# A change to a kernel

A Trainium2 kernel in raw Bass. Each change is traced through the code before it is run; then its result is given, and at the end why.

## The inputs

From the reference program:

~~~python
kernel_name = 'mk_flamingo_gated_d4_seqx_r4_c07a69'
~~~

The reference program's inputs, by name, type and shape:

~~~text
x: float32 [32, 112, 256]
ctx_1024: float32 [32, 375, 256]
mask_BxS2_bk0: bool [32, 375]
mask_BxSxS2_fk0: float32 [32, 112, 375]
mask_BxS2_bf1: bool [32, 375]
mask_BxSxS2_ik1: int32 [32, 112, 375]
g_xattn: float32 [4]
g_ffn: float32 [4]
L0_xattn_Wq: float32 [256, 256]
L0_xattn_bq: float32 [256]
L0_xattn_Wk: float32 [256, 256]
L0_xattn_bk: float32 [256]
L0_xattn_Wo: float32 [256, 256]
L0_xattn_bo: float32 [256]
L0_ffn_Wr: float32 [256, 8]
L0_ffn_norm_w: float32 [8, 256]
L0_ffn_Wg: float32 [8, 256, 512]
L0_ffn_Wu: float32 [8, 256, 512]
L0_ffn_Wd: float32 [8, 512, 256]
L0_ffn_f_norm: float32 [256]
L0_ffn_fWg: float32 [256, 128]
L0_ffn_fWu: float32 [256, 128]
L0_ffn_fWd: float32 [128, 256]
L1_ffn_ew: float32 [6, 3]
L1_ffn_act_w: float32 [6]
L1_ffn_We: float32 [20, 256, 256]
L1_ffn_be: float32 [20, 256]
L1_ffn_Wq: float32 [6, 256, 256]
L1_ffn_Wk: float32 [6, 256, 256]
L1_ffn_Wv: float32 [6, 256, 256]
L1_ffn_Wo: float32 [6, 256, 256]
L1_ffn_ln_g: float32 [256]
L1_ffn_ln_b: float32 [256]
L2_xattn_Wq: float32 [256, 256]
L2_xattn_bq: float32 [256]
L2_xattn_Wk: float32 [256, 256]
L2_xattn_bk: float32 [256]
L2_xattn_Wv: float32 [256, 256]
L2_xattn_bv: float32 [256]
L2_xattn_Wo: float32 [256, 256]
L2_xattn_bo: float32 [256]
L2_ffn_ternary_weight: int32 [256, 256]
L2_ffn_bias: float32 [256]
L2_ffn_act_scale: float32 []
L3_xattn_gamma: float32 [256]
L3_xattn_beta: float32 [256]
L3_ffn_router_w: float32 [8, 256]
L3_ffn_router_b: float32 [8]
L3_ffn_expert_weights: float32 [8, 256, 256]
~~~

## The kernel

This version passes the check below. Parts that the changes do not touch are left out, as marked.

~~~python
import concourse.bass as bass
from concourse import mybir
from contextlib import contextmanager
from itertools import count as counter
F32 = mybir.dt.float32
U32 = mybir.dt.uint32
I32 = mybir.dt.int32
U8 = mybir.dt.uint8
ALU = mybir.AluOpType
ACT = mybir.ActivationFunctionType
AX = mybir.AxisListType
B, S, D, L = 32, 112, 256, 375
P = 128
DC = D // P
# ... lines 15 to 26 left out
def sb(nc, name, shape, dtype):
    return nc.alloc_sbuf_tensor(f"{name}_{next(SERIAL)}", shape, dtype)
# ... lines 29 to 56 left out
def opening_loads(k, w, o, sp):
    def load_x(j):
        sp.dma_start(k.x_sb[:, 2 * j:2 * j + 2, :], k.inputs["x"][:, 2 * j:2 * j + 2, :]).then_inc(k.x_loaded[j], 16)
    def load_ctx_t(j):
        sp.dma_start(w.ctx_t[:, j, :, :], k.ctx_t_dram[j]).then_inc(w.ctx_t_loaded[j], 16)
# ... lines 62 to 80 left out
def opening_constants(k, w, o, s, pool):
# ... lines 82 to 85 left out
    pool.memset(k.half[:, :], 0.5)
# ... lines 87 to 107 left out
def opening_vectors(k, w, o, s, dve, query_bias):
    def norm(j):
        dve.tensor_scalar(w.xn[:, j, :], batch(k.x_sb, j), w.mean_var[:, j, 0:1], w.rstd[:, j:j + 1], ALU.subtract, ALU.mult).then_inc(s["normed"], 1)
# ... lines 111 to 118 left out
    for j in range(2):
        norm(j)
    dve.wait_ge(o.s["product_ready"], 1)
    dve.tensor_scalar(w.a0[:, :, :], k.ps[:, o.PRODUCT:o.PRODUCT + 2, 0:D], -1.0, None, ALU.mult).then_inc(o.s["a_copied"], 1)
    dve.wait_ge(o.s["columns_ready"], 1)
    dve.tensor_scalar(w.c0[:, :], k.ps[:, o.COLUMNS, 0:DC], -1.0, None, ALU.mult).then_inc(o.s["columns_copied"], 1)
    dve.tensor_scalar(w.wqk, k.ps[0:S, o.BIAS, D:2 * D], -1.0, None, ALU.mult).then_inc(o.s["columns_copied"], 1)
    dve.tensor_scalar(w.bqbk[:, :], k.ps[0:S, o.BIAS, 0:1], -1.0, None, ALU.mult).then_inc(o.s["columns_copied"], 1)
    for j in range(2, 4):
        norm(j)
    dve.wait_ge(o.s["columns_copied"], 3)
    dve.wait_ge(s["normed"], 4)
    for j in range(4):
        query_bias(j)
# ... lines 133 to 135 left out
def opening_products(k, o, pe):
# ... lines 137 to 150 left out
        pe.matmul(k.ps[0:S, o.BIAS, 0:1], k.ones[:, 0:S], o.bqk[:, c:c + 1], start=c == 0, stop=c == DC - 1)
    for c in range(DC):
        mm = pe.matmul(k.ps[0:S, o.BIAS, D:2 * D], o.bk[:, c:c + 1].broadcast_to([P, S]), o.wq[:, c, :], start=c == 0, stop=c == DC - 1)
# ... lines 154 to 160 stand in the diff
        w.a0 = sb(nc, "a0", [P, DC, D], F32)
        w.wo_t = sb(nc, "wo_t", [P, DC, D], F32)
        w.c0 = sb(nc, "c0", [P, DC], F32)
        w.bqbk = sb(nc, "bqbk", [S, 1], F32)
        w.gbo = sb(nc, "gbo", [S, D], F32)
        w.ctx_t = sb(nc, "ctx_t", [P, CT, DC, L], F32)
        w.wo_loaded = sem(nc, "wo_loaded")
        w.ctx_t_loaded = [sem(nc, f"ctx_t{j}_loaded") for j in range(CT)]
        stats = w.stats = sb(nc, "stats", [S, B, 6], F32)
        mean_var = w.mean_var = sb(nc, "mean_var", [S, B, 2], F32)
# ... lines 171 to 178 stand in the diff
        probs = sb(nc, "probs", [S, LAG, L], F32)
        neg_top = sb(nc, "neg_top", [S, LAG], F32)
# ... lines 181 to 184 left out
        XNT, Q, SCORE, PT, ATT, OUT = 0, 1, 2, 4, 5, 6
        TOKENS, ROUTED = 10, 3 * G
        XT = 256
        LOGITS, PLACES = (k.ps[0:S, ATT, 256 + i * G * E:256 + (i + 1) * G * E] for i in range(2))
        GROUP = 4
        fill = k.queue.rearrange("(n p r) d -> n p (r d)", n=k.zero_dmas, p=P)
        names = ("stats_done mean_done eps_added rstd_done normed bias_added xn_transposed xn_t_copied q_done q_copied qbk_done mask_copied masks_done "
                 "scores_done logits_done probs_done probs_transposed probs_t_copied att_done att_copied out_done inv_done gain_done residual_done")
        s = {n: sem(nc, n) for n in names.split()}
        o = Fields()
        opening_storage(k, o)
# ... lines 196 to 202 stand in the diff
                opening_loads(k, w, o, sp)
                sp.wait_ge(o.s["zeros_ready"], 1)
                for j in range(CT, B):
                    sp.wait_ge(s["scores_done"], j - CT + 1)
                    sp.dma_start(w.ctx_t[:, j % CT, :, :], k.ctx_t_dram[j]).then_inc(w.ctx_t_loaded[j % CT], 16)
                    if j == 2 * CT:
# ... lines 209 to 212 left out
                    if 2 * CT < j <= 2 * CT + E:
                        sp.dma_start(m.norm[:, j - 2 * CT - 1, :], (k.inputs["L0_ffn_norm_w"][j - 2 * CT - 1])).then_inc(m.s["norms_loaded"], 16)
                    if j == CT:
# ... lines 216 to 218 left out
                    for n in range(2 * (j - CT - 1), min(2 * (j - CT), k.zero_dmas)):
                        if j > CT:
# ... lines 221 to 224 left out
            def _(pool):
                def norm_scale(g):
                    cut = slice(g * GROUP, (g + 1) * GROUP)
                    pool.wait_ge(s["mean_done"], (g + 1) * GROUP)
                    pool.tensor_scalar(var_eps[:, cut], mean_var[:, cut, 1], LN_EPS, None, ALU.add).then_inc(s["eps_added"], 1)
                    pool.wait_ge(s["eps_added"], g + 1)
                    pool.tensor_tensor(rstd[:, cut], var_eps[:, cut], k.neg_half[0:S, 0:GROUP], ALU.pow).then_inc(s["rstd_done"], 1)
                def copy_mask(j):
# ... lines 233 to 236 left out
                    pool.tensor_copy(mask_f[:, j % 2, :], w.pad[0:S, j * L:(j + 1) * L]).then_inc(s["mask_copied"], 1)
# ... lines 238 to 244 left out
                def add_bias(j):
# ... lines 246 to 248 left out
                    pool.wait_ge(s["normed"], j + 1)
                    pool.tensor_tensor(x, x, w.gbo[:, :], ALU.add).then_inc(s["bias_added"], 1)
                def scatter(j):
                    g, turn = divmod(j - 20, G)
# ... lines 253 to 259 left out
                masks(0)
                norm_scale(1)
# ... lines 262 to 268 stand in the diff
                        pool.iota(m.base_i[:, :], pattern=[[CAPACITY, E]], base=0, channel_multiplier=0).then_inc(m.s["iota_ready"], 1)
                    add_bias(j)
                    if j + 1 < B:
                        masks(j + 1)
                    n, turn = divmod(j - 8, HB)
# ... lines 274 to 280 left out
                token_half_scales(k, m, pool, GH * LAST)
# ... lines 282 to 287 left out
            def _(dve):
                def statistics(j):
                    if GROUP <= j < 2 * NB and j % 2 == 0:
# ... lines 291 to 296 left out
                def norm(j):
                    dve.wait_ge(s["rstd_done"], j // GROUP + 1)
                    dve.wait_ge(s["mean_done"], j + 1)
                    if j >= XR:
                        dve.wait_ge(s["xn_transposed"], j - XR + 1)
                    dve.tensor_scalar(xn[:, j % XR, :], batch(k.x_sb, j), mean_var[:, j, 0:1], rstd[:, j:j + 1], ALU.subtract, ALU.mult).then_inc(s["normed"], 1)
                def query_bias(j):
                    if j >= 2:
                        dve.wait_ge(s["qbk_done"], j - 1)
                    dve.tensor_tensor_reduce(out=weighted[:, j % 2, :], in0=xn[:, j % XR, :], in1=w.wqk, scale=1.0, scalar=w.bqbk[:, :],
                                             op0=ALU.mult, op1=ALU.add, accum_out=qbk[:, j:j + 1]).then_inc(s["qbk_done"], 1)
                def mask_scores(j):
                    u, v = j % 2, j % LAG
                    dve.wait_ge(s["scores_done"], j + 1)
# ... lines 311 to 313 left out
                    dve.tensor_tensor_reduce(out=probs[:, v, :], in0=k.ps[0:S, SCORE + u, 0:L], in1=add[:, u, :], scale=1.0, scalar=BIG,
# ... lines 315 to 333 left out
                opening_vectors(k, w, o, s, dve, query_bias)
                for j in range(B + LAG + 1):
                    if j == 0:
                        for i in range(GROUP, 2 * GROUP):
# ... lines 338 to 349 left out
                        token_rows(k, m, t, dve, g, PLACES)
                    if j < B:
                        mask_scores(j)
                    if 0 <= j - LAG + 1 < B:
                        row_gain(j - LAG + 1)
                    if j + XR < B:
                        norm(j + XR)
                        dve.wait_ge(s["normed"], j + XR + 1)
                        query_bias(j + XR)
                    for i in range(2 * GROUP if j == 0 else j + AHEAD, min(j + AHEAD + 1, B)):
                        statistics(i)
                    if 0 <= j - LAG - 1:
                        out_statistics(j - LAG - 1)
                        out_mean(j - LAG - 1)
# ... lines 364 to 367 left out
                    g, turn = divmod(j - 22, G)
# ... lines 369 to 379 left out
                            dve.tensor_scalar(m.fwg[:, c, :], m.fwg[:, c, :], m.f_norm[:, c:c + 1], None, ALU.mult).then_inc(m.s["gate_scaled"], 1)
                shared_vectors(k, m, t, q, dve, PLACES)
# ... lines 382 to 401 stand in the diff
                    act.wait_ge(s["logits_done"], j + 1)
                    act.activation(probs[:, v, :], probs[:, v, :], ACT.Exp, bias=neg_top[:, v:v + 1], scale=-1.0,
                                   accum_out=row_sum[:, j:j + 1]).then_inc(s["probs_done"], 1)
                def copy_probs_t(j):
# ... lines 406 to 409 left out
                    act.activation(probs_t[:, u, :, :], k.ps[0:KR, PT, 0:KC * S].rearrange("p (c q) -> p c q", c=KC), ACT.Copy).then_inc(s["probs_t_copied"], 1)
                def copy_att(j):
                    u = j % 2
                    act.wait_ge(s["att_done"], j + 1)
                    if j >= 2:
                        act.wait_ge(s["out_done"], j - 1)
# ... lines 416 to 440 stand in the diff
                        copy_probs_t(j - 2)
                    if j < B:
# ... lines 443 to 447 left out
                    if j == 20:
                        act.wait_ge(m.s["shared_loaded"], 80)
                        for c in range(DC):
                            act.activation(m.fwu[:, c, :], m.fwu[:, c, :], ACT.Copy, scale=m.f_norm[:, c:c + 1]).then_inc(m.s["up_scaled"], 1)
                shared_scalars(k, t, q, act)
            @block.tensor
            def _(pe):
                def transpose_xn(j):
                    pe.wait_ge(s["normed"], j + 1)
                    if j:
                        pe.wait_ge(s["xn_t_copied"], j)
# ... lines 459 to 484 stand in the diff
                    pe.wait_ge(s["probs_done"], j + 1)
                    if j:
                        pe.wait_ge(s["probs_t_copied"], j)
                    for r in range(KC):
                        mm = pe.transpose(k.ps[0:KR, PT, r * S:(r + 1) * S], probs[:, j % LAG, r * KR:(r + 1) * KR], k.ident[0:S, 0:S])
# ... lines 490 to 496 stand in the diff
                        mm = pe.transpose(k.ps[:, XNT, XT + c * S:XT + (c + 1) * S], t.xr[b // G][:, b % G, c * P:(c + 1) * P], k.ident[0:S, 0:S])
                    mm.then_inc(t.s["transposed"], 1)
                def token_logits(b):
                    g, i = divmod(b, G)
                    n, at = divmod(b, HB)
                    pe.wait_ge(s["att_copied"], b + TOKENS - 2)
# ... lines 503 to 524 left out
                def project_out(j):
# ... lines 526 to 529 left out
                    if j >= 2:
                        pe.wait_ge(s["residual_done"], j - 1)
                    for c in range(DC):
# ... lines 533 to 548 stand in the diff
                        project_out(j - 3)
                    if j < B:
                        scores(j)
# ... lines 552 to 556 left out
                    if 0 <= j - TOKENS < ROUTED:
                        token_logits(j - TOKENS)
# ... lines 559 to 589 left out
def first_routed_norm(k, r, act, j):
    act.wait_ge(r.shifts_done, 1)
    act.activation(r.xn[:, j, :], batch(k.x_sb, j), ACT.Identity, bias=r.shift[:, j:j + 1], scale=r.rstd[:, j:j + 1]).then_inc(r.normed, 1)
def routed_transpose(k, r, pe, j):
    pe.wait_ge(r.normed, j + 1)
# ... lines 595 to 597 left out
        mm = pe.transpose(k.ps[:, R_XT + j % 2, a * S:(a + 1) * S], r.xn[:, j % NB, a * P:(a + 1) * P], k.ident[0:S, 0:S])
    mm.then_inc(r.transposed, 1)
def routed_copy(k, r, act, j):
    act.wait_ge(r.transposed, j + 1)
    act.activation(r.xn_t[:, :, j * S:(j + 1) * S], k.ps[:, R_XT + j % 2, 0:DC * S].rearrange("p (a t) -> p a t", a=DC), ACT.Copy).then_inc(r.xt_copied, 1)
def routed_logits(k, r, pe, t):
# ... lines 604 to 606 left out
    for c in range(DC):
        mm = pe.matmul(k.ps[:, R_LOGITS, t * E3:(t + 1) * E3], r.xn_t[:, c, t * P:(t + 1) * P], r.rw_t[:, c, :], start=c == 0, stop=c == DC - 1)
    mm.then_inc(r.logits_done, 1)
def routed_pieces(j):
    first = j * S
    out = []
    while first < (j + 1) * S:
        t, p = divmod(first, P)
# ... lines 615 to 621 left out
def routed_storage(k, r):
# ... lines 623 to 637 left out
    r.xn_t = sb(nc, "xn_t", [P, DC, B * S], F32)
    r.means_negated = sem(nc, "means_negated")
    r.shifts_done = sem(nc, "shifts_done")
    r.normed = sem(nc, "normed")
# ... lines 642 to 652 left out
MASKED_CT, MASKED_MR = 4, 3
def masked_storage(k, e):
    nc = k.nc
    e.mask_in = sb(nc, "mask_in", [S, MASKED_MR, 2, L], I32)
    e.ctx_t = sb(nc, "ctx_t", [P, MASKED_CT, DC, L], F32)
    e.gamma = sb(nc, "gamma", [S, D], F32)
    e.beta = sb(nc, "beta", [S, D], F32)
    e.ctx_t_loaded = [sem(nc, f"ctx_t{j}_loaded") for j in range(MASKED_CT)]
# ... lines 661 to 671 left out
def load_masked_ctx_t(k, e, sp, j):
    sp.dma_start(e.ctx_t[:, j % MASKED_CT, :, :], k.ctx_t_dram[j]).then_inc(e.ctx_t_loaded[j % MASKED_CT], 16)
# ... lines 674 to 683 left out
def masked_attention(k, r, e):
# ... lines 685 to 688 left out
    CT, MR, LAG, XR, AHEAD = MASKED_CT, MASKED_MR, 3, 4, 10
    with stage(nc):
        xn = sb(nc, "xn", [S, XR, D], F32)
        xn_t = sb(nc, "xn_t", [P, 2, DC, S], F32)
# ... lines 693 to 701 left out
        mask_in, ctx_t, gamma, beta = e.mask_in, e.ctx_t, e.gamma, e.beta
# ... lines 703 to 706 left out
        XNT, SCORE, PT, OUT = 0, 2, 4, 6
        GROUP = 4
# ... lines 709 to 713 left out
        with nc.Block() as block:
            @block.sync
            def _(sp):
                for j in range(CT, B):
                    sp.wait_ge(s["scores_done"], j - CT + 1)
# ... lines 719 to 728 left out
            def _(pool):
                def add_beta(j):
# ... lines 731 to 733 left out
                    pool.wait_ge(s["normed"], j + 1)
# ... lines 735 to 761 left out
            def _(dve):
                def norm(j):
                    dve.wait_ge(e.s["rstd_done"], j // GROUP + 1)
                    dve.wait_ge(e.s["mean_done"], j + 1)
                    if j >= XR:
                        dve.wait_ge(s["xn_transposed"], j - XR + 1)
                    dve.tensor_scalar(xn[:, j % XR, :], batch(k.x_sb, j), e.mean_var[:, j, 0:1], e.rstd[:, j:j + 1], ALU.subtract, ALU.mult).then_inc(s["normed"], 1)
                def mask_scores(j):
                    u, v = j % 2, j % LAG
                    dve.wait_ge(s["scores_done"], j + 1)
# ... lines 772 to 774 left out
                    dve.scalar_tensor_tensor(kept[:, u, :], add[:, u, :], 0.0, k.ps[0:S, SCORE + u, 0:L], ALU.is_equal, ALU.mult).then_inc(s["kept_done"], 1)
# ... lines 776 to 825 left out
            def _(act):
                def add_mask(j):
# ... lines 828 to 833 left out
                    act.activation(add[:, u, :], size[:, u, :], ACT.Relu, bias=masked[:, :], scale=-MASKED).then_inc(s["add_done"], 1)
                def copy_xn(j):
                    u = j % 2
                    act.wait_ge(s["xn_transposed"], j + 1)
                    if j >= 2:
                        act.wait_ge(s["scores_done"], j - 1)
                    act.activation(xn_t[:, u, :, :], k.ps[:, XNT + u, 0:DC * S].rearrange("p (c q) -> p c q", c=DC), ACT.Copy,
                                   scale=-SCALE).then_inc(s["xn_t_copied"], 1)
# ... lines 842 to 846 left out
                def copy_probs_t(j):
# ... lines 848 to 851 left out
                    act.activation(probs_t[:, u, :, :], k.ps[0:KR, PT + u, 0:KC * S].rearrange("p (c q) -> p c q", c=KC), ACT.Copy).then_inc(s["probs_t_copied"], 1)
# ... lines 853 to 885 left out
            def _(pe):
                def transpose_xn(j):
                    u = j % 2
                    pe.wait_ge(s["normed"], j + 1)
                    if j >= 2:
                        pe.wait_ge(s["xn_t_copied"], j - 1)
                    for c in range(DC):
                        mm = pe.transpose(k.ps[:, XNT + u, c * S:(c + 1) * S], xn[:, j % XR, c * P:(c + 1) * P], k.ident[0:S, 0:S])
                    mm.then_inc(s["xn_transposed"], 1)
                def scores(j):
                    u = j % 2
                    pe.wait_ge(s["xn_t_copied"], j + 1)
                    pe.wait_ge(e.ctx_t_loaded[j % CT], 16 * (j // CT + 1))
# ... lines 899 to 902 left out
                    mm.then_inc(s["scores_done"], 1)
# ... lines 904 to 922 left out
                for j in range(B + LAG):
# ... lines 924 to 927 left out
                    if j == B + 1:
                        pe.wait_ge(s["xn_t_copied"], B)
# ... lines 930 to 943 left out
NODES, HEADS, HD = 6, 8, D // 8
EDGES = 20
PAIR = 2
PS = PAIR * S
# ... lines 948 to 984 left out
GH = 2
HB = G // GH
HS = HB * S
ROWS = E * CAPACITY
TILES = 4
UR = TILES * P
# ... lines 991 to 1001 left out
    w.norm = sb(nc, "norm", [P, E, DC], F32)
# ... lines 1003 to 1033 left out
def token_sizes(k, w, pool, g):
    cut = slice(g * G, (g + 1) * G)
    pool.wait_ge(w.s["vars_scaled"], GH * (g + 1))
    pool.tensor_tensor(w.r_inv[:, cut], w.var_eps[:, cut], k.half[0:S, 0:G], ALU.pow).then_inc(w.s["sizes_done"], 1)
    pool.wait_ge(w.s["xr_scales_done"], GH * (g + 1))
# ... lines 1039 to 1046 left out
def routing_storage(k, w, net):
# ... lines 1048 to 1089 left out
    names = ("normed transposed xt_copied logits_done logits_taken logits_read exps_done routes_done places_done places_read dve_step put_ready self_added")
# ... lines 1091 to 1094 left out
def linked(t, dve, ins):
    t.steps += 1
    ins.then_inc(t.s["dve_step"], 1)
# ... lines 1098 to 1100 left out
def token_norm(k, w, t, dve, x):
    g, j = divmod(x, G)
    dve.wait_ge(w.s["xr_scales_done"], x // HB + 1)
    dve.tensor_scalar(t.xr[g][:, j, :], k.x_sb[:, x, :], w.mean_var[:, x, 0:1], w.xr_scale[:, x:x + 1], ALU.subtract, ALU.mult).then_inc(t.s["normed"], 1)
# ... lines 1105 to 1115 left out
def token_pick(k, w, t, dve, g):
# ... lines 1117 to 1120 left out
    for j in range(G):
        ins = dve.max(t.best[:, j, :], t.probs[:, j, :])
    linked(t, dve, ins)
    for j in range(G):
        ins = dve.max_index(t.best_at[:, j, :], t.best[:, j, :], t.probs[:, j, :])
    linked(t, dve, ins)
    linked(t, dve, dve.tensor_copy(t.best_f, t.best_at))
    for r in range(TOP_K):
        ins = dve.tensor_tensor(t.route[:, r, :, :], w.iota[:, :].unsqueeze(1).broadcast_to([S, G, E]), each(t.best_f[:, :, r], E), ALU.is_equal)
    linked(t, dve, ins)
# ... lines 1131 to 1140 left out
        mm = pe.matmul(at[:, (j + 1) * E:G * E].rearrange("p (g e) -> p g e", e=E), k.ones[0:S, 0:S],
                       t.routes[:, j, :].unsqueeze(1).broadcast_to([S, G - 1 - j, E]), start=False, stop=j == G - 2)
    mm.then_inc(t.s["places_done"], 1)
def token_rows(k, w, t, dve, g, at):
# ... lines 1145 to 1147 left out
    ins = dve.scalar_tensor_tensor(t.place, place_ps, float(CAPACITY - 1), w.base[:, :].unsqueeze(1).broadcast_to([S, G, E]), ALU.min, ALU.add)
    linked(t, dve, ins)
    dve.tensor_tensor(w.counts[:, :], w.counts[:, :], t.group_count, ALU.add).then_inc(t.s["places_read"], 1)
    for i, v in enumerate((t.place, t.late)):
        for r in range(TOP_K):
            ins = dve.tensor_tensor(t.picked[:, i, r, :, :], t.route[:, r, :, :], v, ALU.mult)
    linked(t, dve, ins)
# ... lines 1155 to 1157 left out
def token_scatter(k, t, pool, g, n):
    j, r = divmod(n, TOP_K)
# ... lines 1160 to 1163 left out
def token_gains(k, w, t, dve, g):
# ... lines 1165 to 1172 left out
    for r in range(TOP_K):
        ins = dve.tensor_tensor(w.coef[:, r, cut], t.best[:, :, r], t.kept, ALU.mult)
    linked(t, dve, ins)
    linked(t, dve, dve.tensor_tensor(t.coef_sum, w.coef[:, 0, cut], w.coef[:, 1, cut], ALU.add))
    linked(t, dve, dve.tensor_scalar(t.coef_sum, t.coef_sum, tg, None, ALU.add))
    linked(t, dve, dve.tensor_tensor(t.self_gain, t.coef_sum, w.r_inv[:, cut], ALU.mult))
def token_self(k, t, dve, x):
# ... lines 1180 to 1189 stand in the diff
    q.LOGITS = k.ps[0:S, q.LOGITS_BANK, 0:G * E]
    names = "last_transposed last_copied gate_done gated_done up_done hidden_done down_done added"
    q.s = {n: sem(nc, n) for n in names.split()}
LAST = B // G - 1
def shared_scatters(k, w, t, pool):
    token_half_scales(k, w, pool, GH * (LAST + 1) - 1)
# ... lines 1196 to 1200 left out
def shared_vectors(k, w, t, q, dve, PLACES):
    s = q.s
    def hide(n):
        g, h = divmod(n, GH)
        if n == 0:
            dve.wait_ge(q.free["mask_copied"], B)
# ... lines 1207 to 1210 left out
        dve.tensor_tensor(q.hidden[:, g % 2, h, :], q.gated[:, h, :], k.ps[:, q.UP, 0:HS], ALU.mult).then_inc(s["hidden_done"], 1)
    def add_shared(n):
        g, h = divmod(n, GH)
        for j in range(h * HB, (h + 1) * HB):
            x = k.x_sb[:, g * G + j, :]
            pair, u = divmod(g * G + j, 2)
# ... lines 1217 to 1250 left out
def shared_scalars(k, t, q, act):
    s = q.s
    def copy(n):
        h, c = divmod(n, DC)
        act.wait_ge(s["last_transposed"], n + 1)
        act.activation(q.last_t[:, h, c, :], k.ps[:, q.XT + n % 2, 0:HS], ACT.Copy).then_inc(s["last_copied"], 1)
    def gelu(n):
# ... lines 1258 to 1260 left out
        act.activation(q.gated[:, n % GH, :], k.ps[:, q.GATE, 0:HS], ACT.Gelu).then_inc(s["gated_done"], 1)
# ... lines 1262 to 1268 left out
    for n in range(2, GH * (LAST + 1)):
        gelu(n)
def shared_products(k, w, t, q, pe, PLACES):
    s = q.s
    xr_t = t.xr_t + [q.last_t[:, h, :, :] for h in range(GH)]
    def transpose(n):
        h, c = divmod(n, DC)
        if n == 0:
# ... lines 1277 to 1283 stand in the diff
            pe.wait_ge(t.s["normed"], G * LAST + h * HB + i + 1)
            mm = pe.transpose(k.ps[:, q.XT + n % 2, i * S:(i + 1) * S], t.xr[LAST][:, h * HB + i, c * P:(c + 1) * P], k.ident[0:S, 0:S])
        mm.then_inc(s["last_transposed"], 1)
    def route_rows(h):
        pe.wait_ge(s["last_copied"], DC * (h + 1))
        if h == 0:
            pe.wait_ge(q.free["probs_t_copied"], B)
        for i in range(HB):
            j = h * HB + i
            for c in range(DC):
                mm = pe.matmul(q.LOGITS[:, j * E:(j + 1) * E], q.last_t[:, h, c, i * S:(i + 1) * S], w.wr[:, c, :], start=c == 0, stop=c == DC - 1)
            mm.then_inc(t.s["logits_done"], 1)
    def gate_and_up(n):
        if n == 0:
            pe.wait_ge(q.free["logits_done"], B)
            pe.wait_ge(w.s["gate_scaled"], DC)
            pe.wait_ge(w.s["up_scaled"], DC)
        if n >= GH * LAST:
            pe.wait_ge(s["last_copied"], DC * (n - GH * LAST + 1))
        for bank, weights, read, done in ((q.GATE, w.fwg, "gated_done", "gate_done"), (q.UP, w.fwu, "hidden_done", "up_done")):
            if n:
                pe.wait_ge(s[read], n)
            for c in range(DC):
                mm = pe.matmul(k.ps[:, bank, 0:HS], weights[:, c, :], xr_t[n][:, c, :], start=c == 0, stop=c == DC - 1)
            mm.then_inc(s[done], 1)
    def down(n):
        g, h = divmod(n, GH)
        pe.wait_ge(s["hidden_done"], n + 1)
        if n == 0:
            pe.wait_ge(q.free["residual_done"], B)
# ... lines 1314 to 1325 left out
    pe.wait_ge(q.free["att_copied"], B)
# ... lines 1327 to 1331 left out
    for h in range(GH):
# ... lines 1333 to 1338 left out
    for n in range(4, GH * (LAST + 1)):
        gate_and_up(n)
        down(n - 1)
    down(GH * (LAST + 1) - 1)
def run_experts(k, w, t, net):
    nc = k.nc
    UNITS_E = CAPACITY // UR
    N = E * UNITS_E
    with stage(nc):
        rows = sb(nc, "rows", [P, 2, TILES, D], F32)
        rows_t = sb(nc, "rows_t", [P, 2, DC, UR], F32)
        gated = sb(nc, "gated", [P, 2, UR], F32)
        hidden = sb(nc, "hidden", [P, 2, FC, UR], F32)
        out = sb(nc, "out", [P, 2, TILES, D], F32)
        rows_in = [sem(nc, f"rows{u}_in") for u in range(2)]
        rows_out = [sem(nc, f"rows{u}_out") for u in range(2)]
        names = "transposed rows_copied gate_done gated_done up_done hidden_done down_done out_copied"
        s = {n: sem(nc, n) for n in names.split()}
        RT, GATE, UP, DOWN = 0, 2, 4, 6
        with nc.Block() as block:
            @block.sync
            def _(sp):
                for scattered in t.scattered:
                    sp.wait_ge(scattered, 16 * G * TOP_K)
                for u in range(N + 2):
                    if u < N:
                        if u >= 2:
                            sp.wait_ge(s["transposed"], u - 1)
                        sp.dma_start(rows[:, u % 2, :, :], k.queue[u * UR:(u + 1) * UR, :].rearrange("(p t) d -> p t d", p=P)).then_inc(rows_in[u % 2], 16)
# ... lines 1368 to 1407 left out
            def _(act):
                def copy_rows(u):
# ... lines 1410 to 1414 left out
                    for c in range(DC):
                        ins = act.activation(rows_t[:, u % 2, c, :], k.ps[:, RT + c, :], ACT.Copy, scale=w.norm[:, u // UNITS_E, c:c + 1])
                    ins.then_inc(s["rows_copied"], 1)
                copy_rows(0)
                for n in range(N * FC):
# ... lines 1420 to 1422 left out
                    act.activation(gated[:, n % 2, :], k.ps[:, GATE + n % 2, :], ACT.Gelu).then_inc(s["gated_done"], 1)
# ... lines 1424 to 1426 left out
            def _(dve):
# ... lines 1428 to 1433 left out
                for n in range(N * FC):
# ... lines 1435 to 1439 left out
                    dve.tensor_tensor(hidden[:, u % 2, f, :], gated[:, n % 2, :], k.ps[:, UP + n % 2, :], ALU.mult).then_inc(s["hidden_done"], 1)
# ... lines 1441 to 1486 left out
def gathered_attention(k, w, net):
# ... lines 1488 to 1490 left out
    CT, MR, LAG, XR, FR = 4, 3, 3, 4, 5
# ... lines 1492 to 1496 left out
    with stage(nc):
        mask_in = sb(nc, "mask_in", [S, MR, 2, L], F32)
        ctx_t = sb(nc, "ctx_t", [P, CT, DC, L], F32)
# ... lines 1500 to 1507 left out
        xn_t = sb(nc, "xn_t", [P, 2, DC, S], F32)
# ... lines 1509 to 1517 left out
        XNT, SCORE, PT, OUT, PRODUCT, BIAS = 0, 1, 3, 4, 6, 7
# ... lines 1519 to 1528 left out
        ctx_t_loaded = [sem(nc, f"ctx_t{j}_loaded") for j in range(CT)]
        mask_loaded = [sem(nc, f"mask{j}_loaded") for j in range(MR)]
        with nc.Block() as block:
            @block.sync
            def _(sp):
# ... lines 1534 to 1537 left out
                def load_ctx_t(j):
                    if j >= CT:
                        sp.wait_ge(s["scores_done"], j - CT + 1)
                    sp.dma_start(ctx_t[:, j % CT, :, :], k.ctx_t_dram[j]).then_inc(ctx_t_loaded[j % CT], 16)
# ... lines 1542 to 1587 left out
            def _(dve):
# ... lines 1589 to 1600 left out
                def norm(j):
                    dve.wait_ge(s["rstd_done"], j + 1)
                    dve.wait_ge(s["mean_done"], j + 1)
                    if j >= XR:
                        dve.wait_ge(s["xn_transposed"], j - XR + 1)
                    dve.tensor_scalar(xn[:, j % XR, :], batch(k.x_sb, j), mean_var[:, j, 0:1], rstd[:, j:j + 1], ALU.subtract, ALU.mult).then_inc(s["normed"], 1)
# ... lines 1607 to 1672 left out
            def _(act):
# ... lines 1674 to 1685 left out
                def copy_xn(j):
                    u = j % 2
                    act.wait_ge(s["xn_transposed"], j + 1)
                    if j >= 2:
                        act.wait_ge(s["scores_done"], j - 1)
                    act.activation(xn_t[:, u, :, :], k.ps[:, XNT, 0:DC * S].rearrange("p (c q) -> p c q", c=DC), ACT.Copy,
                                   scale=-SCALE).then_inc(s["xn_t_copied"], 1)
# ... lines 1693 to 1730 left out
                def transpose_xn(j):
                    pe.wait_ge(s["normed"], j + 1)
                    if j >= 1:
                        pe.wait_ge(s["xn_t_copied"], j)
                    for c in range(DC):
                        mm = pe.transpose(k.ps[:, XNT, c * S:(c + 1) * S], xn[:, j % XR, c * P:(c + 1) * P], k.ident[0:S, 0:S])
                    mm.then_inc(s["xn_transposed"], 1)
# ... lines 1738 to 1825 left out
VW = 32
UNIT = 4
UNITS = H2 // UNIT
QSCALE = HD2 ** -0.5
PARITIES = 2
PAD = 1e30
def many_headed_storage(k, m):
    nc = k.nc
    m.wq_t, m.wk_t, m.wv_t, m.wo_t = (k.ctx_sb[:, i, 0:DC, :] for i in range(4))
    m.ctx_t = [k.ctx_sb[:, i, :, :].rearrange("p r d -> p (r d)")[:, 0:DC * L].rearrange("p (c l) -> p c l", c=DC) for i in (4, 5)]
# ... lines 1836 to 1846 left out
    norm = k.ctx_sb[0:S, 2, 2, :]
# ... lines 1848 to 1852 left out
def searched_network(k, w, m):
    nc = k.nc
    edges = searched_edges()
    with stage(nc):
# ... lines 1857 to 1877 left out
        EVEN, ODD, SCORE, PT = 0, 1, 2, 6
# ... lines 1879 to 1904 left out
        with nc.Block() as block:
# ... lines 1906 to 2114 left out
            def _(act):
# ... lines 2116 to 2129 left out
                def with_bias(out, bank, bias, c):
                    for a in range(DC):
                        ins = act.activation(out[:, a, :], k.ps[:, bank, a * PS:(a + 1) * PS], ACT.Identity, bias=bias[:, c, a:a + 1])
# ... lines 2133 to 2179 left out
            def _(pe):
# ... lines 2181 to 2250 left out
                def scores(m):
# ... lines 2252 to 2257 left out
                    for b in range(PAIR):
                        for q in range(HQ):
                            for r in range(4):
                                rows = slice(r * HD, (r + 1) * HD)
# ... lines 2262 to 2265 left out
                def attend(m):
# ... lines 2267 to 2270 left out
                    for b in range(PAIR):
                        pe.wait_ge(s["probs_t_copied"], PAIR * m + b + 1)
                        for h in range(HEADS):
                            rows = slice(h % 4 * HD, (h % 4 + 1) * HD)
# ... lines 2275 to 2317 left out
    f.bias = sb(nc, "bias", [1, 2 * D], F32)
# ... lines 2319 to 2348 left out
def many_headed_attention(k, w, f):
    nc = k.nc
    with stage(nc):
        w.v = sb(nc, "v", [KR, 2, KC, H2, VW], F32)
        stats, mean_var, var_eps, rstd, xn = w.stats, w.mean_var, w.var_eps, w.rstd, w.xn
        xn_t = sb(nc, "xn_t", [P, DC, S], F32)
        q_t = sb(nc, "q_t", [P, 2, DC, PARITIES, S], F32)
# ... lines 2356 to 2363 left out
        RING, SMALL, ATT = 6, 6, 7
# ... lines 2365 to 2377 left out
        with nc.Block() as block:
# ... lines 2379 to 2416 left out
                        pool.tensor_scalar(xn[:, u, :], x, mean_var[:, u, 0:1], rstd[:, u:u + 1], ALU.subtract, ALU.mult).then_inc(s["normed"], 1)
# ... lines 2418 to 2428 left out
            def _(dve):
# ... lines 2430 to 2454 left out
                def mask_q(j, n):
# ... lines 2456 to 2458 left out
                    for a in range(DC):
                        for r in range(PARITIES):
                            ins = dve.tensor_scalar(q_t[:, j % 2, a, r, :], late(S)[:, a, :], w.q_scale[:, r:r + 1], w.q_bias[:, a, r:r + 1], ALU.mult, ALU.add)
# ... lines 2462 to 2478 left out
                def norm_att(j):
# ... lines 2480 to 2485 left out
                    half = H2 // DC
                    for a in range(DC):
                        heads = slice(a * half, (a + 1) * half)
                        ins = dve.tensor_tensor(att[:, a * P:(a + 1) * P].rearrange("p (h r e) -> p r h e", h=UNIT, r=2),
# ... lines 2490 to 2534 left out
            def _(act):
# ... lines 2536 to 2542 left out
                def copy_xn(j):
                    act.wait_ge(s["xn_transposed"], j + 1)
                    if j:
                        act.wait_ge(s["q_done"], j)
                    act.activation(xn_t[:, :, :], late(S), ACT.Copy).then_inc(s["xn_t_copied"], 1)
                def copy_k(j, a):
                    act.wait_ge(s["k_done"], DC * j + a + 1)
                    for r in range(PARITIES):
                        ins = act.activation(k_t[:, j % 2, a, r, :], k.ps[:, SMALL, 0:L], ACT.Identity, bias=w.k_bias[:, a, r:r + 1], scale=w.k_keep[:, r:r + 1])
# ... lines 2552 to 2606 left out
            def _(pe):
                def scores(n):
# ... lines 2609 to 2618 left out
                    for h in range(UNIT):
                        rows = slice(h * VW, (h + 1) * VW)
# ... lines 2621 to 2635 left out
                def shifted(n):
# ... lines 2637 to 2642 left out
                    for r in range(KC):
                        for h in range(UNIT):
                            rows = slice(h * VW, (h + 1) * VW)
# ... lines 2646 to 2671 left out
                def project_q(j):
                    pe.wait_ge(s["xn_t_copied"], j + 1)
                    if j >= 3:
                        pe.wait_ge(s["residual_done"], j - 2)
                    for a in range(DC):
                        for c in range(DC):
                            mm = pe.matmul(late(S)[:, a, :], w.wq_t[:, c, a * P:(a + 1) * P], xn_t[:, c, :], start=c == 0, stop=c == DC - 1)
                    mm.then_inc(s["q_done"], 1)
                def transpose_xn(j):
                    if j >= 2:
                        pe.wait_ge(s["normed"], j - 1)
                    pe.wait_ge(s["q_masked"], j)
                    for a in range(DC):
                        mm = pe.transpose(late(S)[:, a, :], xn[:, j % 2, a * P:(a + 1) * P], k.ident[0:S, 0:S])
                    mm.then_inc(s["xn_transposed"], 1)
# ... lines 2687 to 2757 left out
def ternary_layer(k, f, e, r):
    nc = k.nc
    PAIRS = B // 2
    AHEAD = 6
    XT, OUT, OUTS = 0, 2, 4
    with nc.cleanup_on_exit():
# ... lines 2764 to 2769 left out
        nan = sb(nc, "nan", [P, 2, 2 * DC * S], U32)
        with nc.Block() as block:
# ... lines 2772 to 2792 left out
            def _(act):
                def normalise(p):
# ... lines 2795 to 2797 left out
                    for u in range(2):
                        j = 2 * p + u
                        ins = act.activation(normal[:, p % 4, u, :], k.x_sb[:, j, :], ACT.Identity, bias=f.shift[:, j:j + 1], scale=f.gain[:, j:j + 1])
# ... lines 2801 to 2877 left out
def routed_layer(k, r):
    nc = k.nc
    with stage(nc):
        xn, xn_t = r.xn, r.xn_t
# ... lines 2882 to 2901 left out
        with nc.Block() as block:
# ... lines 2903 to 2916 left out
            def _(dve):
# ... lines 2918 to 2924 left out
                def norm(j):
                    dve.wait_ge(r.rstd_done, j // NB + 1)
                    dve.wait_ge(r.mean_done, j + 1)
                    dve.wait_ge(r.transposed, j - XN + 1)
                    dve.tensor_scalar(xn[:, j % XN, :], batch(k.x_sb, j), r.mean_var[:, j, 0:1], r.rstd[:, j:j + 1], ALU.subtract, ALU.mult).then_inc(r.normed, 1)
# ... lines 2930 to 2947 left out
                def find_places(g):
                    dve.wait_ge(s["best_found"], ROUTES[g + 1])
                    for j in range(ROUTES[g], ROUTES[g + 1]):
                        ins = dve.max_index(best_at[:, j, :], best[:, j, :], probs[:, j, :])
# ... lines 2952 to 3075 left out
        k.half = sb(nc, "half", [P, 16], F32)
# ... lines 3077 to 3090 left out
        k.ps = nc.alloc_psum_tensor("ps", [P, 8, 512], F32)
# ... lines 3092 to 3129 left out
ROW = 768
# ... lines 3131 to 3153 left out
def kernel(**inputs):
# ... lines 3155 to 3168 left out
    ctx_t = _by_row(_np.asarray(inputs["ctx_1024"]).transpose(0, 2, 1)).reshape(B, DC, P, L).transpose(0, 2, 1, 3).reshape(B, P, DC * L)
    ctx_t = _np.ascontiguousarray(_np.pad(ctx_t, ((0, 0), (0, 0), (0, ROW - DC * L))))
# ... lines 3171 to 3180 left out
~~~

## The check

Each version is built for the chip and then run in the instruction-level simulator with its race detector on. The run must end, and the outputs must be finite and agree with the reference within bounds. A version can fail by a data race, a semaphore race, a deadlock, NaN or inf, wrong values, a read of memory that it has not written, or a refusal by the build. The simulator fills memory that was never written with NaN and refuses most reads of bytes that still belong to an earlier tile.

## Change 1, to the kernel above

~~~diff
--- before.py
+++ after.py
@@ -154,7 +154,7 @@
     mm.then_inc(o.s["columns_ready"], 1)
 def first_attention(k, m, t):
     nc = k.nc
-    CT, XR, AHEAD, LAG = 4, 4, 10, 3
+    CT, XR, AHEAD, LAG = 4, 5, 10, 3
     with stage(nc):
         w = Fields()
         w.pad = sb(nc, "pad", [P, B * L], U8)
@@ -171,8 +171,8 @@
         var_eps = w.var_eps = sb(nc, "var_eps", [S, B], F32)
         rstd = w.rstd = sb(nc, "rstd", [S, B], F32)
         xn = w.xn = sb(nc, "xn", [S, XR, D], F32)
-        xn_t = sb(nc, "xn_t", [P, 2, DC, S], F32)
-        q_t = sb(nc, "q_t", [P, 2, DC, S], F32)
+        xn_t = sb(nc, "xn_t", [P, 2, DC, PAIR * S], F32)
+        q_t = sb(nc, "q_t", [P, 2, DC, PAIR * S], F32)
         qbk = sb(nc, "qbk", [S, B], F32)
         mask_f = sb(nc, "mask_f", [S, 2, L], F32)
         add = sb(nc, "add", [S, 2, L], F32)
@@ -196,7 +196,7 @@
         w.wqk = o.wk[0:S, 0, :]
         weighted = o.wq[0:S, :, :]
         q = Fields()
-        shared_storage(k, q, w.pad, s)
+        shared_storage(k, q, w.pad, w.ctx_t, s)
         with nc.Block(no_gpsimd_drain=True) as block:
             @block.sync
             def _(sp):
@@ -262,7 +262,7 @@
                 for j in range(B):
                     if j + 1 < B:
                         copy_mask(j + 1)
-                    if j % GROUP == 2 and j // GROUP + 2 < B // GROUP:
+                    if j % GROUP == 1 and j // GROUP + 2 < B // GROUP:
                         norm_scale(j // GROUP + 2)
                     if j == 4:
                         pool.iota(m.iota_i[:, :], pattern=[[1, E]], base=0, channel_multiplier=0).then_inc(m.s["iota_ready"], 1)
@@ -382,20 +382,19 @@
             @block.scalar
             def _(act):
                 def copy_xn(j):
-                    u = j % 2
+                    p, i = divmod(j, PAIR)
                     act.wait_ge(s["xn_transposed"], j + 1)
-                    if j >= 2:
-                        act.wait_ge(s["q_done"], j - 1)
-                    act.activation(xn_t[:, u, :, :], k.ps[:, XNT, 0:DC * S].rearrange("p (c q) -> p c q", c=DC), ACT.Copy).then_inc(s["xn_t_copied"], 1)
-                def copy_q(j):
-                    u = j % 2
-                    act.wait_ge(s["q_done"], j + 1)
-                    if j == 0:
+                    if p >= 2:
+                        act.wait_ge(s["q_done"], p - 1)
+                    act.activation(xn_t[:, p % 2, :, i * S:(i + 1) * S], k.ps[:, XNT, 0:DC * S].rearrange("p (c q) -> p c q", c=DC), ACT.Copy).then_inc(s["xn_t_copied"], 1)
+                def copy_q(p):
+                    act.wait_ge(s["q_done"], p + 1)
+                    if p == 0:
                         act.wait_ge(o.s["columns_copied"], 1)
-                    if j >= 2:
-                        act.wait_ge(s["scores_done"], j - 1)
+                    if p >= 2:
+                        act.wait_ge(s["scores_done"], PAIR * (p - 1))
                     for a in range(DC):
-                        ins = act.activation(q_t[:, u, a, :], k.ps[:, Q, a * S:(a + 1) * S], ACT.Identity, bias=w.c0[:, a:a + 1])
+                        ins = act.activation(q_t[:, p % 2, a, :], k.ps[:, Q, a * PAIR * S:(a + 1) * PAIR * S], ACT.Identity, bias=w.c0[:, a:a + 1])
                     ins.then_inc(s["q_copied"], 1)
                 def exp(j):
                     v = j % LAG
@@ -416,25 +415,25 @@
                     act.activation(att_t[:, u, :, :], k.ps[:, ATT, 0:DC * S].rearrange("p (c q) -> p c q", c=DC), ACT.Copy).then_inc(s["att_copied"], 1)
                 def copy_xt(b):
                     act.wait_ge(t.s["transposed"], b + 1)
-                    act.wait_ge(s["xn_transposed"], min(b + TOKENS + 3, B))
+                    act.wait_ge(s["xn_transposed"], min(b + TOKENS + 4, B))
                     n, i = divmod(b, HB)
                     act.activation(t.xr_t[n][:, :, i * S:(i + 1) * S], k.ps[:, XNT, XT:XT + DC * S].rearrange("p (c q) -> p c q", c=DC), ACT.Copy).then_inc(t.s["xt_copied"], 1)
                 def load_ctx(j):
                     act.wait_ge(s["att_done"], j - NB + 1)
                     act.dma_start(k.ctx_sb[:, j % NB, :, :], k.inputs["ctx_1024"][j % B]).then_inc(k.ctx_first[j % NB], 16)
                 opening_gates(k, o, act)
-                copy_xn(0)
-                copy_xn(1)
+                for j in range(3):
+                    copy_xn(j)
                 copy_q(0)
                 for j in range(B + LAG):
                     if j < NB - 2:
                         act.dma_start(k.ctx_sb[:, j + 2, :, :], k.inputs["ctx_1024"][j + 2]).then_inc(k.ctx_first[j + 2], 16)
-                    if j + 2 < B:
-                        copy_xn(j + 2)
+                    if j + 3 < B:
+                        copy_xn(j + 3)
                     if 0 <= j - TOKENS < ROUTED:
                         copy_xt(j - TOKENS)
-                    if j + 1 < B:
-                        copy_q(j + 1)
+                    if j % PAIR and j + 1 < B:
+                        copy_q((j + 1) // PAIR)
                     if 18 <= j and (j - 18) % G == 0:
                         token_exp(k, t, act, (j - 18) // G)
                     if 0 <= j - 2 < B:
@@ -459,26 +458,26 @@
                     for c in range(DC):
                         mm = pe.transpose(k.ps[:, XNT, c * S:(c + 1) * S], xn[:, j % XR, c * P:(c + 1) * P], k.ident[0:S, 0:S])
                     mm.then_inc(s["xn_transposed"], 1)
-                def project_q(j):
-                    u = j % 2
-                    pe.wait_ge(s["xn_t_copied"], j + 1)
-                    if j:
-                        pe.wait_ge(s["q_copied"], j)
+                def project_q(p):
+                    pe.wait_ge(s["xn_t_copied"], PAIR * (p + 1))
+                    if p:
+                        pe.wait_ge(s["q_copied"], p)
                     else:
                         pe.wait_ge(o.s["a_copied"], 1)
                         pe.wait_ge(o.s["columns_copied"], 3)
                     for a in range(DC):
                         for c in range(DC):
-                            mm = pe.matmul(k.ps[:, Q, a * S:(a + 1) * S], w.a0[:, c, a * P:(a + 1) * P], xn_t[:, u, c, :], start=c == 0, stop=c == DC - 1)
+                            mm = pe.matmul(k.ps[:, Q, a * PAIR * S:(a + 1) * PAIR * S], w.a0[:, c, a * P:(a + 1) * P], xn_t[:, p % 2, c, :], start=c == 0, stop=c == DC - 1)
                     mm.then_inc(s["q_done"], 1)
                 def scores(j):
                     u = j % 2
-                    pe.wait_ge(s["q_copied"], j + 1)
+                    p, i = divmod(j, PAIR)
+                    pe.wait_ge(s["q_copied"], p + 1)
                     pe.wait_ge(w.ctx_t_loaded[j % CT], 16 * (j // CT + 1))
                     if j >= 2:
                         pe.wait_ge(s["logits_done"], j - 1)
                     for c in range(DC):
-                        mm = pe.matmul(k.ps[0:S, SCORE + u, 0:L], q_t[:, u, c, :], w.ctx_t[:, j % CT, c, :], start=c == 0, stop=c == DC - 1)
+                        mm = pe.matmul(k.ps[0:S, SCORE + u, 0:L], q_t[:, p % 2, c, i * S:(i + 1) * S], w.ctx_t[:, j % CT, c, :], start=c == 0, stop=c == DC - 1)
                     mm.then_inc(s["scores_done"], 1)
                 def transpose_probs(j):
                     u = j % 2
@@ -490,7 +489,7 @@
                     mm.then_inc(s["probs_transposed"], 1)
                 def transpose_token(b):
                     pe.wait_ge(t.s["normed"], b + 1)
-                    pe.wait_ge(s["xn_t_copied"], min(b + TOKENS + 2, B))
+                    pe.wait_ge(s["xn_t_copied"], min(b + TOKENS + 3, B))
                     if b:
                         pe.wait_ge(t.s["xt_copied"], b)
                     for c in range(DC):
@@ -533,16 +532,17 @@
                         mm = pe.matmul(k.ps[0:S, OUT + j % 2, 0:D], att_t[:, u, c, :], w.wo_t[:, c, :], start=c == 0, stop=c == DC - 1)
                     mm.then_inc(s["out_done"], 1)
                 opening_products(k, o, pe)
-                transpose_xn(0)
-                transpose_xn(1)
-                project_q(0)
+                for j in range(3):
+                    transpose_xn(j)
+                    if j == 1:
+                        project_q(0)
                 for j in range(B + LAG):
                     if 0 <= j - TOKENS < ROUTED:
                         transpose_token(j - TOKENS)
-                    if j + 2 < B:
-                        transpose_xn(j + 2)
-                    if j + 1 < B:
-                        project_q(j + 1)
+                    if j + 3 < B:
+                        transpose_xn(j + 3)
+                    if j % PAIR and j + 1 < B:
+                        project_q((j + 1) // PAIR)
                     if 0 <= j - 2 < B:
                         transpose_probs(j - 2)
                     if 0 <= j - 3 < B:
@@ -1180,10 +1180,12 @@
     g, j = divmod(x, G)
     at = k.x_sb[:, x, :]
     dve.scalar_tensor_tensor(at, t.xr[g][:, j, :], t.self_gain[:, j:j + 1], at, ALU.mult, ALU.add).then_inc(t.s["self_added"], 1)
-def shared_storage(k, q, pad, free):
+def shared_storage(k, q, pad, ctx_t, free):
     nc = k.nc
-    q.last_t = sb(nc, "last_t", [P, GH, DC, HS], F32)
-    q.gated = sb(nc, "gated", [P, GH, HS], F32)
+    room = ctx_t[:, :, :, :].rearrange("p t c l -> p (t c l)")
+    rows, half = GH * DC * HS, GH * HS
+    q.last_t = room[:, 0:rows].rearrange("p (h c s) -> p h c s", h=GH, c=DC)
+    q.gated = room[:, rows:rows + half].rearrange("p (h s) -> p h s", h=GH)
     q.hidden = pad[:, 0:4 * 2 * GH * HS].bitcast(F32).rearrange("p (u h s) -> p u h s", u=2, h=GH)
     q.free = free
     q.XT, q.GATE, q.UP, q.LOGITS_BANK, q.DOWN = 0, 2, 3, 4, 6
@@ -1277,7 +1279,7 @@
             pe.wait_ge(q.free["xn_t_copied"], B)
             pe.wait_ge(t.s["xt_copied"], G * LAST)
         if n == 1:
-            pe.wait_ge(q.free["q_copied"], B)
+            pe.wait_ge(q.free["q_copied"], B // PAIR)
         if n >= 2:
             pe.wait_ge(s["last_copied"], n - 1)
         for i in range(HB):
~~~

### Trace

1. Hunks in order.
 - `XR` goes from 4 to 5. It touches ring `xn`, and every `j % XR` and `j + XR` on DVE and PE.
 - `xn_t` and `q_t` widen from S to PAIR*S = 224 columns. `xn` gains one slot through XR.
 - `shared_storage` takes `w.ctx_t`.
 - `norm_scale` moves from `j % GROUP == 2` to `== 1` on Pool.
 - ACT `copy_xn` and `copy_q` go to pairs. They touch `q_done`, `q_copied`, `scores_done` and banks XNT=0, Q=1.
 - `copy_xt` waits for one more `xn_transposed`. ACT's run-ahead goes from 2 to 3.
 - PE `project_q` goes to pairs, `scores` reads half of a pair, `transpose_token` waits for one more `xn_t_copied`, and PE's run-ahead becomes 3.
 - `last_t` and `gated` become views of `ctx_t`.
 - The tail wait on `q_copied` becomes B // PAIR = 16.

2. Pair widths. Q holds 2 * 224 = 448 fp32 = 1792 bytes, inside the 2048-byte bank. Each matmul moves 224 columns, below 512. XNT keeps 0..223 for xn and 256..479 for tokens. The two `a` groups in Q run one after the other; group 1's clearing of the bank bits leaves group 0's finished data, as the Trainium skill's PSUM page says that only bits are cleared. The widths hold.

3. `xn_t` slots. `copy_xn(j)` for pair p >= 2 waits `q_done >= p - 1`. For j=4, p=2, that is `q_done >= 1`, so project_q(0) has read slot 0 before it is overwritten. For j=31, p=15, it is 14, so project_q(13) is done with slot 1. This is ordered.

4. `q_t` slots. `copy_q(2)` waits `scores_done >= 2`, so batches 0 and 1 have read slot 0. `scores(4)` waits `q_copied >= 3`, and `copy_q(2)` is issued on ACT at j=3. For p=15, `scores_done >= 28` covers pair 13. `project_q(p)` waits `q_copied >= p` before rewriting Q. Those semaphores match, and the tail's 16 equals the number of pairs.

5. PE/ACT prologue. PE does transpose 0, transpose 1 (waits `xn_t_copied >= 1`), project_q(0) (waits 2), then transpose 2 (waits 2). ACT copies 0, 1 and 2, then `copy_q(0)`. ACT's third copy needs transpose 2, which PE issues after project_q(0), and that needs only two copies. No cycle forms here.

6. Ring of five: which statement normalises each batch? `opening_vectors` runs `for j in range(2): norm(j)` and later `for j in range(2, 4): norm(j)`, then `for j in range(4): query_bias(j)`. That is batches 0 to 3, with literals. The main loop has `if j + XR < B: norm(j + XR)`, which for XR=5 starts at norm(5) and ends at norm(31) at j=26. Batch 4 stands in neither range.

7. Could an unprinted line supply norm(4)? In the version before, XR=4 gave norm(4) at j=0, followed by `dve.wait_ge(s["normed"], j + XR + 1)`, i.e. 5, exactly 4 + 1. The opening is not in the diff, and its own `dve.wait_ge(s["normed"], 4)` agrees with four norms. Lines 133 to 135 and 338 to 349 are not printed. A norm(4) there would have been a second one before, so only a line depending on XR could add it; none is printed.

8. DVE at j=0 by hand. `normed` stands at 4. mask_scores(0) needs `scores_done >= 1`, which PE's scores(0) supplies. norm(5) waits `rstd_done >= 2` (norm_scale(1) stands before Pool's loop), `mean_done >= 6`, and `xn_transposed >= 1`; all can be met. It writes slot 0 and brings `normed` to 5. Next, `dve.wait_ge(s["normed"], j + XR + 1)` asks for 6. Every printed increment of this semaphore is a DVE `norm`, and the next one stands behind this wait on the same queue. The count cannot reach 6.

9. The other engines. PE at j=1 issues transpose_xn(4), waiting `normed >= 5`; norm(5)'s increment satisfies it. It reads `xn[:, 4, :]`, which nothing wrote, so NaN enters XNT and `copy_xn(4)` may carry it to `xn_t`. PE at j=2 then waits in transpose_xn(5) for `normed >= 6`, and stops. project_q(2), at j=3, is never issued, so this NaN reaches no score and no output. Pool's add_bias(5) waits for `normed >= 6` too.

10. Is the unwritten read the first report instead? Unwritten bytes hold the NaN fill, and the check refuses most reads of bytes owned by an earlier tile; xn's slot 4 belongs to the live `xn`. The Trainium skill does not say whether a NaN passing through a transpose stops the run. It stays the competing outcome.

11. Slot 0 reuse: could norm(5) race with query_bias(0)? query_bias(3) waits `qbk_done >= 2`, so query_bias(0) has finished, and `xn_transposed >= 1` covers PE. No race arises before the stop.

12. Moved scale. At j=1 norm_scale(2) is issued, and at j=25 norm_scale(8) is excluded by `< 8`; groups 2 to 7 come at j=1, 5, ..., 21. The wait in it is `mean_done >= 12` at j=1. DVE's printed statistics at j=0 reach `range(2*GROUP, 11)`, and j=1 adds batch 11; any wait of Pool there hangs on DVE's progress, already stopped at j=0. G's definition is not printed, so the size of the views in `ctx_t` is not computed; `last_t`'s writes follow the tail's transposes on PE and `gated`'s the gate matmuls, after the final scores in program order, which the skill's TensorE page gives as completion order for matmuls.

13. Weighing. The missing norm(4) leaves `normed` at 5 while DVE waits for 6, on every schedule. The read of slot 4 comes from the same cause but goes no further than `xn_t`. The forecast is a run that never ends, with a report of the unwritten read as the second possibility.

Verdict before the run: it deadlocks (chance of passing: 3 in 100).

### Result

The version produced NaN or inf.

~~~text
NonfiniteError: ps has 28672 nan elements, 100%
~~~

## Trying a fix

Steps 6 and 9 found it: 28672 is 128 * 224, `copy_xn(4)`'s read of `ps`, all NaN from unwritten `xn[:, 4, :]`. Batch 4 needs norm and bias at j == 0; group 1's statistics likely start there, so widening `opening_vectors` would be too early.

~~~diff
--- before.py
+++ after.py
@@ -353,8 +353,8 @@
                     if 0 <= j - LAG + 1 < B:
                         row_gain(j - LAG + 1)
-                    if j + XR < B:
-                        norm(j + XR)
-                        dve.wait_ge(s["normed"], j + XR + 1)
-                        query_bias(j + XR)
+                    for i in range(GROUP if j == 0 else j + XR, min(j + XR + 1, B)):
+                        norm(i)
+                        dve.wait_ge(s["normed"], i + 1)
+                        query_bias(i)
                     for i in range(2 * GROUP if j == 0 else j + AHEAD, min(j + AHEAD + 1, B)):
                         statistics(i)
~~~

At j == 0 the loop handles batches 4 and 5 in order, and later one batch per round through 31, so `normed` and `qbk_done` count every batch. norm(4) writes the fresh slot; norm(5) needs only the first transpose, already issued. Remaining risks are left-out lines that count `q_done` or `q_copied` per batch, and the size of the views in `ctx_t`. With HS at most 512 columns for one bank, those views need 3072 elements against 3000, but HS is a multiple of 112, so 448 gives 2688, which fits. Chance of passing: 88 in 100.

The patched version passed the check.

The pass bears out the missing batch 4; the patched version was not run on a chip. The patch cures the fault and gives up nothing. "`copy_xn(4)`'s read" is an inference: the message names no instruction. "norm(5) needs only the first transpose" is false: it also waits for `rstd_done` at 2 and `mean_done` at 6. "Likely start there" guesses at the left-out loop body, so the opening stays untested.

## Why change 1 failed

The deciding rule is write before read: `normed` counts norms, not batches, so where a batch's own norm is missing, a count that another batch's norm supplied says nothing of its slot. The rule comes from the code and the check's NaN fill. Before the change `j + XR` began at 4, where the opening's literals end. A chip would be harmed as well: stale bytes in slot 4, and by the printed increments a hang in DVE's wait (not run).

The trace in hindsight. Steps 6 to 8 found the cause and counted `normed` correctly. Step 9 also traced the unwritten read, "NaN enters XNT and `copy_xn(4)` may carry it", but then dismissed it because it "reaches no score and no output". Step 10 left open whether that would stop the run, and step 13 ranked the hang first.

The assumption was that NaN counts only at an output. The check's own wording lists "NaN or inf" and "a read of memory that it has not written" as failures without limiting them to outputs.

The order was also available in print: PE at j=1 needs only `normed` at 5 and `xn_t_copied` at 4 for transpose_xn(4), and ACT's copy_xn(4) needs `xn_transposed` at 5 and `q_done` at 1. By the printed lines all are met without DVE passing its wait for 6, so the read can happen while PE and ACT still move; the lines left out between them are not checked. The report agrees, as it names NaN in `ps` and no deadlock. Both faults are one omission, and the patched version has neither.

To carry over. When a ring depth also sets the first trip of a run-ahead loop, check that the literal prologue and the loop together cover every index once. If a count lets a consumer pass to an unwritten slot before the stall it also causes, expect the unwritten read, here seen as NaN, to be reported before the hang.
